# A change to a kernel

A Trainium2 kernel in raw Bass. Each change is traced through the code before it is run; then its result is given, and at the end why.

## The inputs

From the reference program:

~~~python
kernel_name = 'mk_conv_seq_d1_conv_nhwc192_r4_ff4c45'
~~~

The reference program's inputs, by name, type and shape:

~~~text
x: float32 [16, 56, 56, 48]
L0_conv_norm1_g: float32 [48]
L0_conv_norm1_b: float32 [48]
L0_conv_qkv_w: float32 [48, 144]
L0_conv_qkv_b: float32 [144]
L0_conv_rpb_table: float32 [169, 6]
L0_conv_proj_w: float32 [48, 48]
L0_conv_proj_b: float32 [48]
L0_conv_norm2_g: float32 [48]
L0_conv_norm2_b: float32 [48]
L0_conv_fc1_w: float32 [48, 192]
L0_conv_fc1_b: float32 [192]
L0_conv_fc2_w: float32 [192, 48]
L0_conv_fc2_b: float32 [48]
~~~

## The kernel

This version passes the check below. Parts that the changes do not touch are left out, as marked.

~~~python
import numpy as np
import concourse.bass as bass
from concourse import mybir
from contextlib import ExitStack
B, H, W, C = 16, 56, 56, 48
WS, SS, NH = 7, 3, 6
N = WS * WS
HD = C // NH
HID = 4 * C
NWX = W // WS
EPS = 1e-5
UW = 16
UNITS = B * (H // WS) * NWX // UW
EDGE = UNITS - UNITS // (H // WS)
TOK = UW * N
CH = 7
PT = TOK // CH
HALF = TOK // 2
PAIRS = UW // 2
G, HP = 2, 3
GP = 64
AP_ = GP + N
FULL = 128
KQ = 32
KD = HP * HD
MROW = KQ + KD
HEADS = HP * G
LOW = HD * HEADS
ROWS = LOW + HD * HEADS
TROW = ROWS
HL = 2 * C + 1
COLS = HP * N
CP = HD + 1
SX, SWT = 4096.0, 64.0
SQ = 16.0
SB = SQ * SQ
SM = 4096.0
SV = 64.0
SO = 256.0
# ... lines 40 to 52 left out
def exists(u):
    return not isinstance(u, int) or 0 <= u < UNITS
def done(u):
    return min(max(u + 1, 0), UNITS) if isinstance(u, int) else u + 1
def wait(engine, semaphore, value):
    if not (isinstance(value, int) and value <= 0):
        engine.wait_ge(semaphore, value)
def blocks_of(u, par):
    return 8 * HP * (u - par) + 16 * HP
def v_blocks_of(u, par):
    return 8 * 2 * G * (u - par) + 16 * 2 * G
def swin_block_kernel(nc, x, weights, gains, shifts, w2, b2, rpb, headrow_d, grow_d, maskt, ident, onescol, out):
    f32, f16, bf16 = mybir.dt.float32, mybir.dt.float16, mybir.dt.bfloat16
    ALU, ACT, AX = mybir.AluOpType, mybir.ActivationFunctionType, mybir.AxisListType
    ctx = ExitStack()
    with ctx:
        def sb(name, shape, dt, within=ctx):
            return within.enter_context(nc.sbuf_tensor(name, shape, dt))
        def sem(name):
            return ctx.enter_context(nc.semaphore(name))
        xres = sb("xres", [PT, UNITS, CH * C], f32)
        nmean = sb("nmean", [PT, UNITS, CH], f32)
        nmean2 = sb("nmean2", [PT, UNITS, CH], f32)
        sqsum2 = sb("sqsum2", [PT, UNITS, CH], f32)
        xc = [sb(f"xc{i}", [PT, CH, C], f32) for i in range(2)]
        sq = sb("sq", [PT, CH, C], f32)
        ssum = sb("ssum", [PT, CH], f32)
        sqsum = sb("sqsum", [PT, CH], f32)
        var = sb("var", [PT, CH], f32)
# ... lines 82 to 88 stand in the diff
        w2l = sb("w2l", [128, 3, C], f16)
        b2t = sb("b2t", [PT, C], f32)
        b2r = sb("b2r", [1, 2, CH, C], f16)
        ones = sb("ones", [1, FULL], f16)
        idt = sb("idt", [FULL, FULL], f16)
        wide = ctx.enter_context(nc.psum_tensor("banks", [128, 8, 512], f32))
# ... lines 95 to 100 stand in the diff
        s_prep = sem("weights_prepared")
        s_prep_p = sem("shift_products")
        s_link = sem("preparation_chain")
        s_sum = sem("sums_ready")
        s_sqsum = sem("sums_of_squares_ready")
        s_mean = sem("mean_ready")
        s_xc = sem("centred")
        s_sq = sem("squared")
        s_var = sem("variance_ready")
        s_pow = sem("rstd_ready")
# ... lines 111 to 118 stand in the diff
        s_qfull = sem("q_projected")
        s_qhigh = sem("q_high_ready")
        s_qlow = sem("q_low_ready")
        s_vfull = sem("v_projected")
        s_vhigh = sem("v_high_ready")
        s_vlow = sem("v_low_ready")
        s_out = sem("out_projected")
        s_xres = sem("residual_added")
        s_sb = sem("score_operands_ready")
# ... lines 128 to 134 left out
        s_m16 = sem("m16_ready")
        s_mtp = sem("m_transposed")
        s_mT = sem("mT_ready")
        s_mrow = sem("m_rows_written")
        s_st = sem("tscores_full")
        s_exp = sem("probs_ready")
        s_pl = sem("probs_low_ready")
        s_pv = sem("pv_done")
# ... lines 143 to 145 left out
        s_olo = sem("o_low_ready")
        s_otp = sem("o_transposed")
        s_OT = sem("OT_ready")
# ... lines 149 to 177 left out
        def ln_mean_scalar(act, u, n):
            act.wait_ge(s_sum, n)
            nc.scalar.activation(of_unit(nmean, u), ssum[:, :], ACT.Copy, scale=-1.0 / C).then_inc(s_mean, 1)
# ... lines 181 to 193 left out
        def ln_variance_scalar(act, n):
            act.wait_ge(s_pow, n)
            act.wait_ge(s_sqsum, n)
            nc.scalar.activation(var[:, :], sqsum[:, :], ACT.Copy, bias=EPS, scale=1.0 / C).then_inc(s_var, 1)
        def ln_rsqrt(pool, n):
            wait(pool, s_xn, n - 1)
            pool.wait_ge(s_var, n)
            nc.gpsimd.tensor_tensor(rstd[:, :], var[:, :], mhalf[:, :], ALU.pow).then_inc(s_pow, 1)
        def ln_scale(pool, par, n):
            wait(pool, s_xlo, n - 1)
# ... lines 204 to 222 stand in the diff
            return sb(name, shape, dt, actx)
        w32 = sba("w32", [HL, WCOLS], f32)
        wqkv = sba("wqkv", [HL, WF1], f32)
        gain = sba("gain", [2 * C, 2], f32)
        shift = sba("shift", [C, 2, HL], f32)
        w2f = sba("w2f", [128, 3, C], f32)
        wpsum = sba("wpsum", [HL, 1], f32)
        rpb32 = sba("rpb32", [AP_, 2, COLS], f32)
        mask32 = sba("mask32", [AP_, 4, COLS], f32)
        bs_h = sba("bs_h", [AP_, 4, COLS], f16)
        bt_h = sba("bt_h", [AP_, 4, COLS], f16)
# ... lines 234 to 240 stand in the diff
        QAg = [sba(f"QAg{i}", [FULL, UW, G, GP], f16) for i in range(2)]
        KAh = [sba(f"KAh{i}", [FULL, HP, UW, N], f16) for i in range(2)]
        KAg = [sba(f"KAg{i}", [FULL, UW, G, GP], f16) for i in range(2)]
        Qh = [sba(f"Qh{i}", [FULL, 2, HP, UW, N], f16) for i in range(2)]
        Vn = [sba(f"Vn{i}", [FULL, 2, G, PAIRS * HP, CP], f16) for i in range(2)]
        Vb = [sba(f"Vb{i}", [FULL, 2, 2, G, PAIRS * HP * CP], f16) for i in range(2)]
        rowmax = sba("rowmax", [AP_, UW, HP], f32)
        m16 = sba("m16", [AP_, FULL], f16)
        mT = sba("mT", [HP * UW, AP_], f16)
        p32 = [sba(f"p32_{i}", [AP_, HP, 2, GP], f32) for i in range(4)]
        pl = [sba(f"pl{i}", [AP_, HP, 2, GP], f16) for i in range(4)]
        rsum = sba("rsum", [AP_, 2, 4 * HP, G], f32)
        on = sba("on", [AP_, PAIRS, C], f32)
        otok = sba("otok", [AP_, PAIRS, FULL], f16)
        OT = sba("OT", [HL, TOK + FULL - PT], f16)
        xc2 = sba("xc2", [PT, CH, C], f32)
        sq2 = sba("sq2", [PT, CH, C], f32)
# ... lines 258 to 282 left out
        def _(sp):
            def load(u, par):
                wait(sp, s_x[par], 8 * (u - par))
                sp.dma_start(xres[:, bass.ds(u, 1), :], x[bass.ds(u, 1), :, :].rearrange("u p n -> p u n")).then_inc(s_x[par], 16)
            load(0, 0)
            for dst, src in ((w32, weights), (shift, shifts), (gain, gains), (idt, ident)):
                sp.dma_start(dst[:], src).then_inc(s_const, 16)
            load(1, 1)
            for dst, src in ((rpb32[0:PT], rpb[0:PT]), (rpb32[PT:AP_], rpb[PT:AP_]), (mask32[0:PT], maskt[0:PT]),
                             (mask32[PT:AP_], maskt[PT:AP_]), (w2f[:], w2), (b2t[:], b2)):
                sp.dma_start(dst, src).then_inc(s_tabs, 16)
            def step(t, par, late):
                new = 1 - par
                if exists(t - 1):
                    sp.wait_ge(s_mT, done(t - 1))
                    for g in range(G):
                        sp.dma_start(Qh[new][TROW + g:TROW + g + 1, 1, :, :, :].rearrange("o a w n -> o (a w) n"),
                                     mT[:, g * GP:g * GP + N]).then_inc(s_mrow, 16)
                if exists(t + 1):
                    sp.wait_ge(s_klow, 2 * done(t + 1))
                    for hp in range(HP):
                        sp.dma_start(KAh[new][hp:ROWS:HP, hp, :, :], KA[new][hp:ROWS:HP, :, :]).then_inc(s_sb, 16)
                if exists(t):
                    if not exists(t + 1):
                        sp.wait_ge(s_qlow, 2 * done(t))
# ... lines 308 to 319 stand in the diff
                if isinstance(t, int) and t == EDGE + 1:
                    load(t + 6, par)
            attention_phase(sp, step, None, None)
        @block.gpsimd
        def _(pool):
            nc.gpsimd.memset(mhalf[:, :], -0.5).then_inc(s_pow, 1)
            pool.wait_ge(s_pow, 1)
            for k in KAh:
# ... lines 328 to 330 left out
            for k in Vb:
                i = nc.gpsimd.memset(k[:, :, :, :, :], 0.0)
            i.then_inc(s_vz, 1)
            def step(t, par, late):
                def low(u, p):
                    pool.wait_ge(s_exp, PAIRS * u + p + 1)
# ... lines 337 to 363 left out
                if exists(t - 2):
                    pool.wait_ge(s_ohi, done(t - 2))
                    nc.gpsimd.tensor_tensor(otok[:, :, C:2 * C], on[:, :, :], otok[:, :, 0:C],
                                            ALU.subtract).then_inc(s_olo, 1)
# ... lines 368 to 371 left out
        def _(act):
            def step(t, par, late):
                new = 1 - par
                def k_high(j):
                    act.wait_ge(s_kfull, 2 * (t + 1) + j + 1)
                    wait(act, s_klow, 2 * t + j + 1)
                    nc.scalar.activation(KM[:, 8 * j:8 * j + 8, :], lin[:, 0:HALF].rearrange("p (w n) -> p w n", n=N),
                                         ACT.Copy, scale=lorow[:, 0:1]).then_inc(s_khigh, 1)
                def q_high(j):
                    src = (aux, lin)[j][:, 0:HALF].rearrange("p (w n) -> p w n", n=N)
                    act.wait_ge(s_qfull, 2 * (t + 1) + j + 1)
                    if j == 0:
                        wait(act, s_qg, done(t - 1))
                        if exists(t - 1):
                            act.wait_ge(s_tb[new], blocks_of(t - 1, new))
                    nc.scalar.activation(QAB[new][:, 0, 8 * j:8 * j + 8, :], src, ACT.Copy,
                                         scale=SQ / (SX * SWT)).then_inc(s_qhigh, 1)
                def v_high():
# ... lines 390 to 397 stand in the diff
                    wait(act, s_pv, PAIRS * u + p - 3)
                    src = st[p % 2][0:AP_, 0:2 * COLS].rearrange("p (w a n) -> p w a n", w=2, n=N)
                    nc.scalar.activation(p32[p % 4][:, :, :, 0:N].rearrange("p a w n -> p w a n"), src, ACT.Exp,
                                         scale=1.0 / SB).then_inc(s_exp, 1)
                if exists(t - 2):
                    exp(t - 2, 4)
                    exp(t - 2, 5)
                if exists(t + 2):
# ... lines 406 to 408 left out
                if exists(t - 3):
                    act.wait_ge(s_otp, done(t - 3))
                    nc.scalar.activation(OT[:, 0:TOK].rearrange("p (w n) -> p w n", n=N),
                                         psT[0:HL, :].rearrange("p (w n) -> p w n", n=GP)[:, :, 0:N],
                                         ACT.Copy).then_inc(s_OT, 1)
# ... lines 414 to 423 left out
                if exists(t):
                    wait(act, s_st, PAIRS * done(t - 2))
                    act.wait_ge(s_klow, 2 * done(t))
                    nc.scalar.activation(KAg[par][:, :, 0, 0:N], KA[par][:, :, :], ACT.Copy,
                                         scale=grow[:, 0:1]).then_inc(s_kg[0], 1)
                if exists(t + 1):
                    q_high(0)
                if exists(t + 3):
                    ln_mean_scalar(act, t + 3, t + 4)
                if exists(t - 1):
                    exp(t - 1, 0)
                if exists(t):
# ... lines 436 to 452 stand in the diff
                    act.wait_ge(s_norm, 2 * done(t - 2))
                    nc.scalar.activation(otok[:, :, 0:C], on[:, :, :], ACT.Copy).then_inc(s_ohi, 1)
                if exists(t + 1):
                    v_high()
                if exists(t + 3):
                    ln_square(act, new, t + 4)
            def tables():
                act.wait_ge(s_prep, 1)
            attention_phase(act, step, None, tables)
        @block.tensor
        def _(pe):
            pe.wait_ge(s_const, NCONST)
            nc.tensor.matmul(banks[0][0:HL, 0:WF1], shift[:, 0, :], w32[0:C, 0:WF1], start=True, stop=True).then_inc(s_prep_p, 1)
            nc.tensor.matmul(banks[1][0:HL, 0:WP - WF1], shift[:, 1, :], w32[0:C, WF1:WP], start=True, stop=True)\
              .then_inc(s_prep_p, 1)
# ... lines 468 to 479 stand in the diff
                    else:
                        pe.wait_ge(s_klow, 2 * (t + 1) + 1)
                    project(lin, WK, j).then_inc(s_kfull, 1)
                def q_piece(j):
# ... lines 484 to 501 stand in the diff
                    i.then_inc(s_vfull, 1)
                def out_piece():
                    pe.wait_ge(s_OT, done(t - 3))
                    wait(pe, s_qlow, 2 * done(t + 1))
                    if not exists(t + 1):
                        wait(pe, s_xres, done(t - 4))
                    for c in range(CH):
                        tok = OT[:, c * PT:c * PT + FULL]
                        dst = lin[:, c * YW:(c + 1) * YW]
                        nc.tensor.matmul(dst, tok, wh[:, WP:WP + YW], start=True, stop=False)
                        i = nc.tensor.matmul(dst, tok, wl[:, WP:WP + YW], start=False, stop=True)
                    i.then_inc(s_out, 1)
                def bias_pair(bank, table, in_last_strip, p, start):
# ... lines 515 to 517 left out
                    else:
                        src = table[:, kind:kind + 1, :].to_broadcast([AP_, 2, COLS])
                    nc.tensor.matmul(bank[:, 0:2 * COLS].rearrange("p (w n) -> p w n", w=2), idt[0:AP_, :], src,
                                     start=start, stop=False, skip_group_check=True)
                def scores(u, upar, p):
                    bank = sc[:, p % 2, :]
                    if p == 0 and isinstance(u, int) and u == 0:
                        pe.wait_ge(s_prep, 2)
                    if p == 0:
                        pe.wait_ge(s_sb, 16 * HP * done(u))
                        pe.wait_ge(s_qg, done(u))
                    if p % 2 == 0:
                        wait(pe, s_max, PAIRS // 2 * u + p // 2)
                    bias_pair(bank, bs_h, wrapped(u, late), p, True)
                    for w in range(2):
                        i = nc.tensor.matmul(bank[:, w * COLS:(w + 1) * COLS],
                                             QAg[upar][:, 2 * p + w, :, :].rearrange("p g n -> p (g n)"),
                                             KAh[upar][:, :, 2 * p + w, :], start=False, stop=True, skip_group_check=True)
                    i.then_inc(s_s, 1)
                def t_scores(u, upar, p):
# ... lines 538 to 543 left out
                    wait(pe, s_exp, PAIRS * u + p - 1)
# ... lines 545 to 552 left out
                def pv(u, upar, p):
                    pe.wait_ge(s_pl, PAIRS * u + p + 1)
                    if p == 0:
                        pe.wait_ge(s_vb[upar], v_blocks_of(u, upar))
                    if p % 4 == 0:
                        wait(pe, s_norm, 2 * (u - 1) + p // 4 + 1)
                    for hp in range(HP):
                        at = (p % 4 * HP + hp) * 2 * G * CP
                        dst = po[p // 4][:, at:at + 2 * G * CP].rearrange("p (w g d) -> p w g d", w=2, g=G)
                        for k, (pr, level) in enumerate(((p_high(p), 0), (p_high(p), 1), (pl[p % 4], 0))):
                            v = Vb[upar][0:AP_, level, :, :, (p * HP + hp) * CP:(p * HP + hp + 1) * CP]
                            i = nc.tensor.matmul(dst, pr[:, hp, :, :].rearrange("p w n -> p (w n)"), v,
                                                 start=(k == 0), stop=(k == 2))
# ... lines 566 to 585 stand in the diff
                if exists(t - 2):
                    t_scores(t - 2, par, 6)
                    pv(t - 2, par, 3)
                if exists(t):
                    scores(t, par, 2)
                    scores(t, par, 3)
                if exists(t + 1):
                    k_piece(1)
                if exists(t - 2):
                    t_scores(t - 2, par, 7)
                    pv(t - 2, par, 4)
                if exists(t):
                    scores(t, par, 4)
                    scores(t, par, 5)
                if exists(t + 1):
                    q_piece(0)
                if exists(t - 1):
                    t_scores(t - 1, new, 0)
                    t_scores(t - 1, new, 1)
                if exists(t - 2):
                    pv(t - 2, par, 5)
                if exists(t):
                    scores(t, par, 6)
                if exists(t + 1):
                    q_piece(1)
                if exists(t):
                    scores(t, par, 7)
                if exists(t - 2):
                    pv(t - 2, par, 6)
                if exists(t - 1):
# ... lines 616 to 625 stand in the diff
                if exists(t - 3):
                    out_piece()
                if exists(t + 1):
# ... lines 629 to 639 stand in the diff
            attention_phase(pe, step, None, tables)
        @block.vector
        def _(dve):
            chain = [0]
            def link(i):
                chain[0] += 1
                i.then_inc(s_link, 1)
                dve.wait_ge(s_link, chain[0])
# ... lines 648 to 660 stand in the diff
            nc.vector.memset(OT[:, TOK:TOK + FULL - PT], 0.0)
            for k in pl:
                nc.vector.memset(k[:, :, :, N:GP], 1.0)
            nc.vector.memset(m16[:, :], 0.0)
            flat = "p w n -> p (w n)"
            def step(t, par, late):
                new = 1 - par
                def k_low(j):
                    piece = slice(8 * j, 8 * j + 8)
                    dve.wait_ge(s_khigh, 2 * (t + 1) + j + 1)
                    if j == 0:
                        for g in range(G):
                            wait(dve, s_kg[g], done(t - 1))
                        wait(dve, s_sb, 16 * HP * done(t - 1))
                    nc.vector.scalar_tensor_tensor(KA[new][:, piece, :], lin[:, 0:HALF].rearrange("p (w n) -> p w n", n=N),
                                                   SQ / (SX * SWT), KM[:, piece, :], ALU.mult,
                                                   ALU.subtract).then_inc(s_klow, 1)
                def q_low(j):
                    piece = slice(8 * j, 8 * j + 8)
                    dve.wait_ge(s_qhigh, 2 * (t + 1) + j + 1)
                    nc.vector.scalar_tensor_tensor(QAB[new][:, 1, piece, :],
                                                   (aux, lin)[j][:, 0:HALF].rearrange("p (w n) -> p w n", n=N),
                                                   SQ / (SX * SWT), QAB[new][:, 0, piece, :],
# ... lines 684 to 693 stand in the diff
                def rmax(p):
                    dve.wait_ge(s_s, PAIRS * t + p + 2)
                    if p == 0:
                        wait(dve, s_m16, done(t - 1))
                    nc.vector.tensor_reduce(rowmax[:, 2 * p:2 * p + 4, :].rearrange("p (k w) a -> p k (w a)", k=2),
                                            sc[0:AP_, :, 0:2 * COLS].rearrange("p k (a n) -> p k a n", n=N),
                                            AX.X, ALU.max).then_inc(s_max, 1)
                def invert_sums(b):
                    dve.wait_ge(s_pv, PAIRS * (t - 2) + 4 * b + 4)
                    sums = po[b][0:AP_, 0:4 * HP * 2 * G * CP].rearrange("p (a w g d) -> p a w g d", w=2, g=G, d=CP)[:, :, 0, :, HD]
                    nc.vector.reciprocal(rsum[:, b, :, :], sums).then_inc(s_rsum, 1)
                def normalize(b):
                    dve.wait_ge(s_rsum, 2 * (t - 2) + b + 1)
                    for w in range(2):
                        r = slice(w * GP, w * GP + N)
                        o = po[b][r, 0:4 * HP * 2 * G * CP].rearrange("p (a w g d) -> p a w g d", w=2, g=G, d=CP)[:, :, w, :, :]
                        dst = on[r, 4 * b:4 * b + 4, :].rearrange("p a (h g d) -> p (a h) g d", g=G, d=HD)
                        rs = rsum[r, b, :, :]
                        i = nc.vector.tensor_tensor(dst, o[:, :, :, 0:HD], rs.unsqueeze(3).to_broadcast([N, 4 * HP, G, HD]),
                                                    ALU.mult)
                    i.then_inc(s_norm, 1)
# ... lines 715 to 721 stand in the diff
                    rmax(0)
                if exists(t + 1):
                    k_low(0)
                if exists(t):
                    rmax(2)
                if exists(t + 3):
                    dve.wait_ge(s_x[new], 8 * (t + 3 - new) + 16)
                    ln_sum(dve, t + 3, t + 4)
                if exists(t + 1):
# ... lines 731 to 733 left out
                if exists(t):
                    rmax(4)
                if exists(t - 5):
                    dve.wait_ge(s_sq2, done(t - 5))
                    nc.vector.tensor_reduce(of_unit(sqsum2, t - 5), sq2[:, :, :], AX.X, ALU.add).then_inc(s_sqsum2, 1)
                if exists(t - 2):
                    wait(dve, s_olo, done(t - 3))
                    normalize(0)
# ... lines 742 to 748 stand in the diff
                    q_low(1)
                if exists(t - 2):
                    invert_sums(1)
                    normalize(1)
                if exists(t + 1):
                    wait(dve, s_s, PAIRS * done(t - 1))
                    dve.wait_ge(s_qhigh, 2 * done(t + 1))
                    for g in range(G):
                        i = block(QAg[new], QAB[new][:, 0, :, :], g)
                    i.then_inc(s_qg, 1)
                if exists(t):
                    dve.wait_ge(s_max, PAIRS // 2 * done(t))
                    nc.vector.tensor_scalar(m16[:, 0:HP * UW].rearrange("p (a w) -> p a w", a=HP),
                                            rowmax[:, :, :].rearrange("p w a -> p a w"), -1.0 / SM, LOGP * SB / SM,
                                            ALU.mult, ALU.add).then_inc(s_m16, 1)
                if exists(t - 3):
                    dve.wait_ge(s_out, done(t - 3))
                    y = lin[0:PT, 0:CH * YW].rearrange("p (c n) -> p c n", n=YW)
                    nc.vector.scalar_tensor_tensor(of_unit(nmean2, t - 3), y[:, :, C], -1.0 / (SO * SWT * C), of_unit(nmean, t - 3),
                                                   ALU.mult, ALU.add)
                    nc.vector.scalar_tensor_tensor(x_of(t - 3), y[:, :, 0:C], 1.0 / (SO * SWT), x_of(t - 3),
# ... lines 770 to 772 left out
            def prepare_weights():
                dve.wait_ge(s_const, NCONST)
                dve.wait_ge(s_prep_p, 2)
                row = w32[2 * C:HL, :]
                link(nc.vector.tensor_tensor(row[:, 0:WF1], row[:, 0:WF1], banks[0][2 * C:HL, 0:WF1], ALU.add))
                link(nc.vector.tensor_tensor(row[:, WF1:WP], row[:, WF1:WP], banks[1][2 * C:HL, 0:WP - WF1], ALU.add))
                link(nc.vector.tensor_scalar(w32[0:2 * C, 0:WF1], w32[0:2 * C, 0:WF1], gain[:, 0:1], None, ALU.mult))
                link(nc.vector.tensor_scalar(w32[0:2 * C, WF1:WP], w32[0:2 * C, WF1:WP], gain[:, 1:2], None, ALU.mult))
                link(nc.vector.tensor_scalar(w32[:, WQ:WQ + FULL], w32[:, WQ:WQ + FULL], float(HD ** -0.5), None, ALU.mult))
                link(nc.vector.memset(wqkv[:, 0:WV], 0.0))
                nc.vector.memset(wqkv[2 * C:HL, WK + TROW:WK + TROW + G], SM / SQ)
                for j in range(HEADS):
                    at = j % G * KQ + j % HP * HD
                    for half in range(2):
                        first = half * LOW + j
                        nc.vector.tensor_copy(wqkv[:, WQ:WV].rearrange("p (a n) -> p a n", a=2)
                                              [:, :, first:first + HEADS * (HD - 1) + 1:HEADS],
                                              w32[:, WQ:WV].rearrange("p (a n) -> p a n", a=2)[:, :, at:at + HD])
                for g in range(G):
                    i = nc.vector.tensor_copy(wqkv[:, WV + g * HP * HD:WV + (g + 1) * HP * HD].rearrange("p (h d) -> p h d", d=HD),
                                              w32[:, WV:WV + C].rearrange("p (h g d) -> p h g d", g=G, d=HD)[:, :, g, :])
                link(i)
                link(nc.vector.tensor_scalar(wh[:, WQ:WF1], wqkv[:, :], SWT, None, ALU.mult))
                link(nc.vector.scalar_tensor_tensor(wl[:, WQ:WF1], wqkv[:, :], SWT, wh[:, WQ:WF1], ALU.mult, ALU.subtract))
                link(nc.vector.tensor_scalar(wh[:, WF1:WCOLS], w32[:, WF1:WCOLS], SWT, None, ALU.mult))
                link(nc.vector.scalar_tensor_tensor(wl[:, WF1:WCOLS], w32[:, WF1:WCOLS], SWT, wh[:, WF1:WCOLS],
                                                    ALU.mult, ALU.subtract))
                link(nc.vector.tensor_reduce(wpsum[:, :], w32[:, WP:WP + C], AX.X, ALU.add))
                link(nc.vector.tensor_scalar(wh[:, WPS:WPS + 1], wpsum[:, :], SWT, None, ALU.mult))
                link(nc.vector.scalar_tensor_tensor(wl[:, WPS:WPS + 1], wpsum[:, :], SWT, wh[:, WPS:WPS + 1],
                                                    ALU.mult, ALU.subtract))
                link(nc.vector.tensor_reduce(lorow[:, :], idt[:, LOW:ROWS], AX.X, ALU.add))
                link(nc.vector.tensor_scalar(lorow[:, :], lorow[:, :], SQ / (SX * SWT), None, ALU.mult))
                for g in range(G):
                    nc.vector.tensor_reduce(grow[:, g:g + 1], idt[:, g:FULL:G], AX.X, ALU.add)
                dve.wait_ge(s_vz, 1)
                nc.vector.memset(rowmax[:, :, :], 0.0).then_inc(s_prep, 1)
            def prepare_tables():
                dve.wait_ge(s_tabs, NTABS)
                f = "p a n -> p (a n)"
                for k, (hi, lo) in enumerate(((bs_h, None), (bt_h, bt_l))):
                    for a in range(4):
                        both = p32[a][:, :, :, :].rearrange("p a w n -> p (a w n)")[:, 0:COLS]
                        link(nc.vector.tensor_tensor(both, mask32[:, a, :], rpb32[:, k, :], ALU.add))
                        link(nc.vector.tensor_scalar(hi[:, a, :], both, SB, None, ALU.mult))
                        if lo is not None:
                            link(nc.vector.scalar_tensor_tensor(lo[:, a, :], both, SB, hi[:, a, :], ALU.mult, ALU.subtract))
                for k in p32:
                    nc.vector.memset(k[:, :, :, N:GP], 1.0)
                link(nc.vector.tensor_scalar(w2h[:, :, :], w2f[:, :, :], SWT, None, ALU.mult))
                nc.vector.scalar_tensor_tensor(w2l[:, :, :].rearrange(f), w2f[:, :, :].rearrange(f), SWT,
                                               w2h[:, :, :].rearrange(f), ALU.mult, ALU.subtract).then_inc(s_prep, 1)
# ... lines 825 to 831 stand in the diff
        mxn = [sb(f"mxn{i}", [PT, CH, C], f32) for i in range(2)]
        var2 = sb("var2", [PT, UNITS, CH], f32)
        std2 = sb("std2", [PT, UNITS, CH], f32)
        rstd2 = sb("rstd2", [PT, UNITS, CH], f32)
        square2 = sb("square2", [PT, UNITS, CH], f32)
        refined2 = sb("refined2", [PT, UNITS, CH], f32)
        parts = (slice(0, EARLY), slice(EARLY, UNITS))
        def g_high(par):
            return gel[par][:, :, :].bitcast(bf16)[:, :, 1::2]
        def hT_of(par, lo, hi):
            return hT[par][0:HL, :, :].rearrange("p c n -> p (c n)")[:, lo:hi]
# ... lines 843 to 854 left out
        def _(sp):
            def step(t, par):
                def store(half):
                    cols = slice(half * CH * C // 2, (half + 1) * CH * C // 2)
                    sp.dma_start(out[bass.ds(t - 1, 1), :, cols].rearrange("u p n -> p (u n)"),
                                 ybuf[1 - par][:, cols]).then_inc(s_store[1 - par], 16)
                if exists(t - 1):
                    sp.wait_ge(s_yo, done(t - 1))
                    store(0)
                elif exists(t):
                    sp.wait_ge(s_h, 3 * done(t))
                if exists(t + 2):
                    sp.wait_ge(s_mlo, done(t + 2))
                if exists(t - 1):
                    store(1)
                if exists(t + 2):
                    sp.dma_start_transpose(hT[par][:, :, :], htok[par][:, :, :].rearrange("p c n -> p (c n)"))\
                      .then_inc(s_hT[par], 16)
            mlp_phase(sp, step)
            for par in range(2):
                sp.wait_ge(s_store[par], 32 * UNITS // 2)
        @block.gpsimd
        def _(pool):
            def step(t, par):
# ... lines 879 to 882 left out
                if exists(t + 3):
# ... lines 884 to 886 left out
                    elif u == 0:
# ... lines 888 to 894 left out
        def _(act):
            def step(t, par):
                def gelu(k):
                    act.wait_ge(s_h, 3 * t + k + 1)
                    hb = banks[3 * par + k]
# ... lines 900 to 902 left out
                    nc.scalar.activation(gel[par][:, k, 0:cols], hb[:, 0:cols], ACT.Gelu,
                                         scale=1.0 / (SX * SWT)).then_inc(s_g, 1)
                if isinstance(t, int) and t == 0:
                    act.wait_ge(s_pads, 2)
                if exists(t + 2):
# ... lines 908 to 910 left out
                    nc.scalar.activation(htok[par][:, :, 0:C], mxn[par][:, :, :], ACT.Copy, scale=SX).then_inc(s_mhi, 1)
# ... lines 912 to 922 left out
        def _(pe):
            def step(t, par):
                if exists(t):
                    pe.wait_ge(s_hT[par], hT_landed(t, par))
                    wait(pe, s_g, 3 * (t - 1))
                    for k in range(2):
                        lo, hi = (0, HTOK) if k == 0 else (HTOK, TOK)
                        dst = banks[3 * par + k][:, 0:hi - lo]
                        nc.tensor.matmul(dst, wh[:, WF1:WF1 + FULL], hT_of(par, lo, hi), start=True, stop=False)
                        nc.tensor.matmul(dst, wl[:, WF1:WF1 + FULL], hT_of(par, lo, hi), start=False, stop=True).then_inc(s_h, 1)
                    for k in range(2):
                        lo, hi = (0, HTOK) if k == 0 else (HTOK, TOK)
                        col = WF1B + k * FULL
                        for m, wt in enumerate((wh, wl)):
                            i = nc.tensor.matmul(banks[3 * par + 2][:, 0:hi - lo], wt[:, col:col + FULL], hT_of(par, lo, hi),
                                                 start=(k == 0 and m == 0), stop=(k == 1 and m == 1), skip_group_check=True)
                    i.then_inc(s_h, 1)
                if exists(t - 1):
                    pe.wait_ge(s_gl, 3 * t)
                    wait(pe, s_yo, t - 2)
                    y = banks[7 - par][:, 0:CH * C]
# ... lines 944 to 947 left out
                    for c in range(CH):
                        k, at = c // 4, (c % 4) * PT
                        dst = banks[7 - par][:, c * C:(c + 1) * C]
# ... lines 951 to 958 left out
        def _(dve):
            chain = [0]
            def link(i):
                chain[0] += 1
                i.then_inc(s_newton, 1)
                dve.wait_ge(s_newton, chain[0])
            for part in parts:
                nc.vector.tensor_scalar(var2[:, part, :], sqsum2[:, part, :], 1.0 / C, EPS, ALU.mult, ALU.add).then_inc(s_var2, 1)
            for k, part in enumerate(parts):
                dve.wait_ge(s_std2, k + 1)
                link(nc.vector.reciprocal(rstd2[:, part, :], std2[:, part, :]))
                link(nc.vector.tensor_tensor(square2[:, part, :], rstd2[:, part, :], rstd2[:, part, :], ALU.mult))
                link(nc.vector.scalar_tensor_tensor(square2[:, part, :], square2[:, part, :], -0.5, var2[:, part, :],
# ... lines 972 to 979 stand in the diff
            dve.wait_ge(s_pads, 1)
            nc.vector.scalar_tensor_tensor(b2r[:, 1, :, :], b2, SWT, b2r[:, 0, :, :], ALU.mult, ALU.subtract)
            for k in (*gel, *gl):
                i = nc.vector.memset(k[:, :, :], 0.0)
            i.then_inc(s_pads, 1)
            def step(t, par):
                def split(k):
                    dve.wait_ge(s_g, 3 * t + k + 1)
# ... lines 988 to 992 left out
                if exists(t + 2):
                    dve.wait_ge(s_mhi, done(t + 2))
                    nc.vector.scalar_tensor_tensor(htok[par][:, :, C:2 * C], mxn[par][:, :, :], SX, htok[par][:, :, 0:C],
# ... lines 996 to 1000 left out
                if exists(t - 1):
                    dve.wait_ge(s_y, done(t - 1))
                    wait(dve, s_store[1 - par], 16 * (t - 1 - (1 - par)))
                    nc.vector.scalar_tensor_tensor(ybuf[1 - par][:, :].rearrange("p (c n) -> p c n", n=C),
                                                   banks[7 - par][0:PT, 0:CH * C].rearrange("p (c n) -> p c n", n=C),
# ... lines 1006 to 1015 left out
def _weights(qkv_w, qkv_b, proj_w, proj_b, fc1_w, fc1_b):
# ... lines 1017 to 1019 left out
    w = np.zeros((HL, WCOLS), np.float32)
    for k, at in enumerate((WQ, WK)):
        cols = qkv[:, k * C:(k + 1) * C].reshape(HL, HP, G, HD)
        for quadrant in range(4):
            c = at + quadrant * KQ
            w[:, c:c + KD] = cols[:, :, quadrant % 2, :].reshape(HL, KD)
# ... lines 1026 to 1033 left out
def _position_bias(table):
# ... lines 1035 to 1037 left out
    out = np.zeros((AP_, 2, HP, N), np.float32)
    for g in range(G):
        for hp in range(HP):
            m = table[:, 2 * hp + g][at]
            out[g * GP:g * GP + N, 0, hp] = m
            out[g * GP:g * GP + N, 1, hp] = m.T
    return out.reshape(AP_, 2, COLS)
def _window_mask():
    out = np.zeros((AP_, 4, HP, N), np.float32)
    i = np.arange(N)
    for kind in range(4):
# ... lines 1049 to 1052 left out
        for g in range(G):
            out[g * GP:g * GP + N, kind] = m[:, None, :]
    return out.reshape(AP_, 4, COLS)
def kernel(**inputs):
# ... lines 1057 to 1059 left out
    shifts = np.zeros((C, 2, HL), np.float32)
# ... lines 1061 to 1063 left out
    headrow = np.zeros((FULL, HP), np.float32)
    grow = np.zeros((FULL, G), np.float32)
    for quadrant in range(4):
        for hp in range(HP):
            headrow[quadrant * KQ + hp * HD:quadrant * KQ + (hp + 1) * HD, hp] = 1.0
# ... lines 1069 to 1075 left out
    onescol = np.zeros((2, AP_, 2, PAIRS, HP, G, CP), np.float16)
    for g in range(G):
        onescol[0, g * GP:g * GP + N, :, :, :, g, HD] = SV / SO
    arrays = {
# ... lines 1080 to 1090 left out
        "onescol": onescol.reshape(2, AP_, 2, PAIRS, HP, G * CP),
# ... lines 1092 to 1099 left out
~~~

## The check

Each version is built for the chip and then run in the instruction-level simulator with its race detector on. The run must end, and the outputs must be finite and agree with the reference within bounds. A version can fail by a data race, a semaphore race, a deadlock, NaN or inf, wrong values, a read of memory that it has not written, or a refusal by the build. The simulator fills memory that was never written with NaN and refuses most reads of bytes that still belong to an earlier tile.

## Change 1, to the kernel above

~~~diff
--- before.py
+++ after.py
@@ -82,7 +82,7 @@
         rstd = sb("rstd", [PT, CH], f32)
         mhalf = sb("mhalf", [PT, CH], f32)
         xn = sb("xn", [PT, CH, C], f32)
-        xtok = sb("xtok", [PT, CH, FULL], f16)
+        xtok = [sb(f"xtok{i}", [PT, CH, FULL], f16) for i in range(2)]
         wh = sb("wh", [HL, WCOLS + 1], f16)
         wl = sb("wl", [HL, WCOLS + 1], f16)
         w2h = sb("w2h", [128, 3, C], f16)
@@ -95,6 +95,7 @@
         banks = [wide[:, i, :] for i in range(8)]
         lin, sc, st, po, aux = banks[0], wide[:, 1:3, :], banks[3:5], banks[5:7], banks[7]
         psT = aux.bitcast(f16)
+        psM = banks[3].bitcast(f16)[:, 2 * FULL * 3:2 * FULL * 3 + AP_]
         s_x = [sem(f"x_loaded{i}") for i in range(2)]
         s_const = sem("weights_loaded")
         s_tabs = sem("tables_loaded")
@@ -111,8 +112,7 @@
         s_xn = sem("normalized")
         s_xhi = sem("x_high_ready")
         s_xlo = sem("x_low_ready")
-        s_xtp = sem("x_transposed")
-        s_xT = sem("xT_ready")
+        s_xT = [sem(f"x_transposed{i}") for i in range(2)]
         s_kfull = sem("k_projected")
         s_khigh = sem("k_high_ready")
         s_klow = sem("k_low_ready")
@@ -204,19 +204,17 @@
             pool.wait_ge(s_pow, n + 1)
             nc.gpsimd.tensor_tensor(xn[:, :, :], xc[par][:, :, :], rstd[:, :].unsqueeze(2).to_broadcast([PT, CH, C]),
                                     ALU.mult).then_inc(s_xn, 1)
-        def ln_high(act, n):
+        def landed(u, par):
+            return 8 * (u - par) + 16
+        def ln_high(act, u, par, n):
             act.wait_ge(s_xn, n)
-            wait(act, s_xtp, n - 1)
-            nc.scalar.activation(xtok[:, :, 0:C], xn[:, :, :], ACT.Copy, scale=SX).then_inc(s_xhi, 1)
-        def ln_low(dve, n):
+            if exists(u - 2):
+                act.wait_ge(s_xT[par], landed(u - 2, par))
+            nc.scalar.activation(xtok[par][:, :, 0:C], xn[:, :, :], ACT.Copy, scale=SX).then_inc(s_xhi, 1)
+        def ln_low(dve, par, n):
             dve.wait_ge(s_xhi, n)
-            nc.vector.scalar_tensor_tensor(xtok[:, :, C:2 * C], xn[:, :, :], SX, xtok[:, :, 0:C],
+            nc.vector.scalar_tensor_tensor(xtok[par][:, :, C:2 * C], xn[:, :, :], SX, xtok[par][:, :, 0:C],
                                            ALU.mult, ALU.subtract).then_inc(s_xlo, 1)
-        def x_transposes(pe, n):
-            pe.wait_ge(s_xlo, n)
-            for c in range(CH):
-                i = nc.tensor.transpose(psT[:, c * PT:(c + 1) * PT], xtok[:, c, :], idt[0:PT, 0:PT])
-            i.then_inc(s_xtp, 1)
         actx = ExitStack()
         ctx.enter_context(actx)
         def sba(name, shape, dt):
@@ -234,7 +232,7 @@
         bt_l = sba("bt_l", [AP_, 4, COLS], f16)
         lorow = sba("lorow", [FULL, 1], f32)
         grow = sba("grow", [FULL, G], f32)
-        xT = [sba(f"xT{i}", [HL, UW, GP], f16) for i in range(2)]
+        xT = [sba(f"xT{i}", [FULL, TOK + FULL - 2 * N], f16) for i in range(2)]
         QAB = [sba(f"QAB{i}", [FULL, 2, UW, N], f16) for i in range(2)]
         KA = [sba(f"KA{i}", [FULL, UW, N], f16) for i in range(2)]
         KM = sba("KM", [FULL, UW, N], f16)
@@ -308,12 +306,20 @@
                         sp.wait_ge(s_vlow, done(t))
                     wait(sp, s_st, PAIRS * done(t - 2))
                     for hp in range(HP):
+                        if hp == HP - 1 and exists(t + 2):
+                            sp.wait_ge(s_xlo, t + 3)
                         sp.dma_start(Qh[par][hp:ROWS:HP, :, hp, :, :], QAB[par][hp:ROWS:HP, :, :, :]).then_inc(s_tb[par], 16)
+                elif exists(t + 2):
+                    sp.wait_ge(s_xlo, t + 3)
+                if exists(t + 2):
+                    sp.dma_start_transpose(xT[par][:, 0:TOK].rearrange("p (c n) -> p c n", n=PT),
+                                           xtok[par][:, :, :].rearrange("p c n -> p (c n)")).then_inc(s_xT[par], 16)
+                if exists(t):
                     wait(sp, s_pv, PAIRS * done(t - 2))
                     for w in range(2):
                         for g in range(G):
-                            sp.dma_start(Vb[par][g * GP:(g + 1) * GP, :, w, g, :],
-                                         Vn[par][w * GP:(w + 1) * GP, :, g, :, :].rearrange("p l a d -> p l (a d)"))\
+                            sp.dma_start(Vb[par][g * GP:g * GP + N, :, w, g, :],
+                                         Vn[par][w * N:(w + 1) * N, :, g, :, :].rearrange("p l a d -> p l (a d)"))\
                               .then_inc(s_vb[par], 16)
                 if exists(t + 5) and not late:
                     load(t + 5, new)
@@ -390,8 +396,8 @@
                     act.wait_ge(s_vfull, done(t + 1))
                     if exists(t - 1):
                         act.wait_ge(s_vb[new], v_blocks_of(t - 1, new))
-                    nc.scalar.activation(Vn[new][:, 0, :, :, 0:HD].rearrange("p g a d -> p (g a) d"),
-                                         aux[:, 0:PAIRS * C].rearrange("p (a d) -> p a d", d=HD), ACT.Copy,
+                    nc.scalar.activation(Vn[new][0:2 * N, 0, :, :, 0:HD].rearrange("p g a d -> p (g a) d"),
+                                         aux[0:2 * N, 0:PAIRS * C].rearrange("p (a d) -> p a d", d=HD), ACT.Copy,
                                          scale=SV / (SX * SWT)).then_inc(s_vhigh, 1)
                 def exp(u, p):
                     act.wait_ge(s_st, PAIRS * u + p + 1)
@@ -436,17 +442,13 @@
                     nc.scalar.activation(KAg[par][:, :, 1, 0:N], KA[par][:, :, :], ACT.Copy,
                                          scale=grow[:, 1:2]).then_inc(s_kg[1], 1)
                 if exists(t + 2):
-                    ln_high(act, t + 3)
+                    ln_high(act, t + 2, par, t + 3)
                 if exists(t - 1):
                     exp(t - 1, 1)
                 if exists(t + 1):
                     q_high(1)
                 if exists(t - 1):
                     exp(t - 1, 2)
-                if exists(t + 2):
-                    act.wait_ge(s_xtp, done(t + 2))
-                    nc.scalar.activation(xT[par][:, :, 0:N], psT[0:HL, 0:TOK].rearrange("p (w n) -> p w n", n=N),
-                                         ACT.Copy).then_inc(s_xT, 1)
                 if exists(t - 1):
                     exp(t - 1, 3)
                 if exists(t - 2):
@@ -468,12 +470,12 @@
             def step(t, par, late):
                 new = 1 - par
                 def project(bank, col, j):
-                    tok = xT[new][:, 8 * j:8 * j + 8, 0:N]
+                    tok = xT[new][0:HL, j * HALF:(j + 1) * HALF]
                     nc.tensor.matmul(bank[:, 0:HALF], wh[:, col:col + FULL], tok, start=True, stop=False)
                     return nc.tensor.matmul(bank[:, 0:HALF], wl[:, col:col + FULL], tok, start=False, stop=True)
                 def k_piece(j):
                     if j == 0:
-                        pe.wait_ge(s_xT, done(t + 1))
+                        pe.wait_ge(s_xT[new], landed(t + 1, new))
                         wait(pe, s_xres, done(t - 4))
                         if not exists(t - 4):
                             wait(pe, s_qlow, 2 * done(t))
@@ -484,18 +486,14 @@
                     if j == 0:
                         wait(pe, s_OT, done(t - 3))
                         if not exists(t - 3):
-                            wait(pe, s_mT, done(t - 1))
                             wait(pe, s_vlow, done(t))
                     else:
                         pe.wait_ge(s_klow, 2 * (t + 1) + 2)
                     project((aux, lin)[j], WQ, j).then_inc(s_qfull, 1)
                 def v_piece():
-                    if exists(t + 2):
-                        pe.wait_ge(s_xT, done(t + 2))
-                    else:
-                        pe.wait_ge(s_qlow, 2 * (t + 1) + 1)
+                    pe.wait_ge(s_qlow, 2 * (t + 1) + 1)
                     for p in range(PAIRS):
-                        tok = xT[new][:, 2 * p:2 * p + 2, :].rearrange("p w n -> p (w n)")
+                        tok = xT[new][0:HL, 2 * p * N:2 * p * N + FULL]
                         dst = aux[:, 0:PAIRS * C].rearrange("p (g a n) -> p g a n", g=G, n=HP * HD)[:, :, p, :]
                         nc.tensor.matmul(dst, tok, wh[:, WV:WV + C].rearrange("p (g n) -> p g n", g=G), start=True, stop=False)
                         i = nc.tensor.matmul(dst, tok, wl[:, WV:WV + C].rearrange("p (g n) -> p g n", g=G), start=False, stop=True)
@@ -566,20 +564,17 @@
                     i.then_inc(s_pv, 1)
                 if exists(t - 1):
                     pe.wait_ge(s_m16, done(t - 1))
+                    nc.tensor.transpose(psM, m16[:, :], idt[0:AP_, 0:AP_]).then_inc(s_mtp, 1)
+                if exists(t + 1):
+                    k_piece(0)
+                if exists(t):
+                    scores(t, par, 1)
+                if exists(t - 3):
+                    pe.wait_ge(s_olo, done(t - 3))
                     if exists(t):
                         pe.wait_ge(s_vlow, done(t))
                     else:
                         wait(pe, s_OT, done(t - 4))
-                    nc.tensor.transpose(psT[:, 0:AP_], m16[:, :], idt[0:AP_, 0:AP_]).then_inc(s_mtp, 1)
-                if exists(t + 1):
-                    k_piece(0)
-                if exists(t):
-                    scores(t, par, 1)
-                if exists(t - 3):
-                    pe.wait_ge(s_olo, done(t - 3))
-                    wait(pe, s_mT, done(t - 1))
-                    if not exists(t - 1):
-                        wait(pe, s_OT, done(t - 4))
                     for k in range(PAIRS):
                         i = nc.tensor.transpose(psT[:, k * FULL:k * FULL + AP_], otok[:, k, :], idt[0:AP_, 0:AP_])
                     i.then_inc(s_otp, 1)
@@ -616,10 +611,6 @@
                     t_scores(t - 1, new, 2)
                 if exists(t - 2):
                     pv(t - 2, par, 7)
-                if exists(t + 2):
-                    if exists(t + 1):
-                        pe.wait_ge(s_qlow, 2 * (t + 1) + 1)
-                    x_transposes(pe, t + 3)
                 if exists(t - 1):
                     t_scores(t - 1, new, 3)
                     pv(t - 1, new, 0)
@@ -629,11 +620,11 @@
                     v_piece()
                 if exists(t - 1):
                     t_scores(t - 1, new, 4)
-                if exists(t + 1):
-                    scores(t + 1, new, 0)
-                if exists(t - 1):
                     t_scores(t - 1, new, 5)
                     pv(t - 1, new, 1)
+                if exists(t + 1):
+                    scores(t + 1, new, 0)
+                if exists(t - 1):
                     pv(t - 1, new, 2)
             def tables():
                 pe.wait_ge(s_prep, 1)
@@ -648,13 +639,13 @@
             for k in (*QAg, *KAg):
                 nc.vector.memset(k[:, :, :, :], 0.0)
             for k in xT:
-                nc.vector.memset(k[:, :, :], 0.0)
+                nc.vector.memset(k[:, TOK:TOK + FULL - 2 * N], 0.0)
             for k in Vn:
-                link(nc.vector.memset(k[:, :, :, :, HD:CP], 0.0))
-                for w in range(2):
-                    nc.vector.memset(k[w * GP:w * GP + N, 0, :, :, HD:CP], SV / SO)
-            nc.vector.memset(xtok[:, :, 2 * C:HL], SX)
-            nc.vector.memset(xtok[:, :, HL:FULL], 0.0)
+                nc.vector.memset(k[:, 1, :, :, HD:CP], 0.0)
+                nc.vector.memset(k[:, 0, :, :, HD:CP], SV / SO)
+            for k in xtok:
+                nc.vector.memset(k[:, :, 2 * C:HL], SX)
+                nc.vector.memset(k[:, :, HL:FULL], 0.0)
             nc.vector.memset(otok[:, :, 2 * C:HL], SO)
             nc.vector.memset(otok[:, :, HL:FULL], 0.0)
             nc.vector.memset(on[:, :, :], 0.0)
@@ -684,10 +675,10 @@
                                                    ALU.mult, ALU.subtract).then_inc(s_qlow, 1)
                 def v_low():
                     dve.wait_ge(s_vhigh, done(t + 1))
-                    nc.vector.scalar_tensor_tensor(Vn[new][:, 1, :, :, 0:HD].rearrange("p g a d -> p (g a) d"),
-                                                   aux[:, 0:PAIRS * C].rearrange("p (a d) -> p a d", d=HD),
+                    nc.vector.scalar_tensor_tensor(Vn[new][0:2 * N, 1, :, :, 0:HD].rearrange("p g a d -> p (g a) d"),
+                                                   aux[0:2 * N, 0:PAIRS * C].rearrange("p (a d) -> p a d", d=HD),
                                                    SV / (SX * SWT),
-                                                   Vn[new][:, 0, :, :, 0:HD].rearrange("p g a d -> p (g a) d"),
+                                                   Vn[new][0:2 * N, 0, :, :, 0:HD].rearrange("p g a d -> p (g a) d"),
                                                    ALU.mult, ALU.subtract).then_inc(s_vlow, 1)
                 def block(dst, src, g):
                     return nc.vector.tensor_scalar(dst[:, :, g, 0:N], src, grow[:, g:g + 1], None, ALU.mult)
@@ -715,7 +706,7 @@
                 if exists(t - 1):
                     dve.wait_ge(s_mtp, done(t - 1))
                     wait(dve, s_mrow, 16 * G * done(t - 2))
-                    nc.vector.tensor_copy(mT[:, :], psT[0:HP * UW, 0:AP_]).then_inc(s_mT, 1)
+                    nc.vector.tensor_copy(mT[:, :], psM[0:HP * UW, :]).then_inc(s_mT, 1)
                 if exists(t + 2):
                     ln_sum_squares(dve, t + 3)
                 if exists(t):
@@ -742,7 +733,7 @@
                 if exists(t + 1):
                     q_low(0)
                 if exists(t + 2):
-                    ln_low(dve, t + 3)
+                    ln_low(dve, par, t + 3)
                 if exists(t):
                     rmax(6)
                 if exists(t + 1):
@@ -825,7 +816,7 @@
             attention_phase(dve, step, prepare_weights, prepare_tables)
         actx.close()
         hT = [sb(f"hT{i}", [FULL, CH, PT], f16) for i in range(2)]
-        htok = [xtok, sb("htok", [PT, CH, FULL], f16)]
+        htok = xtok
         gel = [sb(f"gel{i}", [128, 3, GW], f32) for i in range(2)]
         gl = [sb(f"gl{i}", [128, 3, GW], f16) for i in range(2)]
         ybuf = [sb(f"ybuf{i}", [PT, CH * C], f32) for i in range(2)]
@@ -972,8 +963,6 @@
                                                     ALU.mult, ALU.mult))
                 nc.vector.scalar_tensor_tensor(refined2[:, part, :], square2[:, part, :], 1.5, rstd2[:, part, :],
                                                ALU.add, ALU.mult).then_inc(s_rstd2, 1)
-            nc.vector.memset(htok[1][:, :, 2 * C:HL], SX)
-            nc.vector.memset(htok[1][:, :, HL:FULL], 0.0)
             nc.vector.memset(ones[:, :], 1.0)
             b2 = b2t[0:1, :].unsqueeze(1).to_broadcast([1, CH, C])
             nc.vector.tensor_scalar(b2r[:, 0, :, :], b2, SWT, None, ALU.mult).then_inc(s_pads, 1)
~~~

### Trace

1. The diff, in order.
 - `xtok` becomes two [112, 7, 128] f16 buffers.
 - `psM` is new: f16 columns 768 to 880 of `banks[3]`.
 - `s_xtp` and the single `s_xT` become `s_xT[2]`, counted by DMA.
 - `ln_high` and `ln_low` index `xtok[par]`; `x_transposes` goes.
 - `xT` becomes [128, 814].
 - The sync queue gains an `s_xlo` wait and `dma_start_transpose`; the `Vb` DMAs move N rows per head group.
 - `v_high` and `v_low` use rows 0:98.
 - The ScalarE copy into `xT` goes.
 - `project` and `v_piece` slice the flat `xT`, with changed waits.
 - The `m16` transpose goes to `psM`; the `s_vlow` wait moves to the `otok` transposes.
 - `scores(t + 1, new, 0)` moves after `pv(t - 1, new, 1)`.
 - Memsets change, `mT` is copied from `psM`, and `htok = xtok`.

2. Shapes. PT = 112, TOK = 784, N = 49, HALF = 392. The transpose takes [112, 7*128] to [128, 7, 112], the same form as the MLP phase's `hT`. `v_piece` at p = 7 reads columns 686:814, exactly the width of `xT`. Columns 784:814 come from the VectorE memset. Output rows 98 to 127 of `aux` are garbage, but both copies read `aux[0:2 * N]`. All bytes have writers.

3. Does `Vb` hold unwritten rows? The pool memsets every `Vb` to 0.0 before `s_vz`. The DMAs now write rows g*64 to g*64+48, and the gap rows 49:64 stay zero. In `Vn` the two memsets address different levels, so the dropped `link` guards no overlap. This closes.

4. Does the transpose overwrite `xT[par]` while unit t's projections read it? At step t it writes unit t+2. Normally the sync queue has first passed `sp.wait_ge(s_klow, 2 * done(t + 1))`. The projections behind that count come after `v_piece` of unit t on TensorE, whose matmuls complete in program order. For t = -2 and t = -1 no older unit of that parity exists. This hazard is ordered.

5. Counts: `landed(0, 0)` = 16, `landed(2, 0)` = 32, `landed(1, 1)` = 16; one transpose adds 16 to its parity. `k_piece(0)` waits for `landed(t + 1, new)`, and `ln_high` waits for `landed(u - 2, par)` before reusing `xtok[par]`. The next increment of a parity requires `s_xlo` two units on, which follows those waits. There is no semaphore race here. All transposes are issued from one queue, so the two-stream corruption in the Trainium skill's DMA page does not arise.

6. Could the new sync wait block? At step t, `s_xlo >= t + 3` needs `ln_low`, which follows `q_low(0)` of unit t+1. That needs `xT` of unit t+1 (transposed in step t-1) and the key pieces. `t_scores(t - 1, new, 0)` needs the `mT` rows, which the same queue issued before this wait. `q_high(0)` needs `s_tb[new]` of unit t-1, issued a step earlier. No cycle appears.

7. The `aux` bank. In step t TensorE writes the `otok` transposes, then query piece 0, then values. The first waits for `s_vlow >= done(t)`, the second for `s_OT`, the third for `s_qlow >= 2(t+1)+1`. With the `m16` transpose gone from this bank, the removed `s_mT` waits are not needed there. When unit t does not exist, `s_OT` of t-4 covers the bank.

8. The new use of bank 3. `st` is `banks[3:5]`, so even pairs of `t_scores` use `banks[3]`, fp32 columns 0:294. `psM` lies at fp32 columns 384 onward. The bytes are disjoint, but the bank is the same and both cover the lower quadrants. The Trainium skill's PSUM page says a TensorE write and another engine's access to one bank and quadrant collide even at disjoint columns, so order is needed.

9. Is the `psM` write ordered after ScalarE's reads of bank 3? Take t = 2. Near the end of step 1 TensorE runs `t_scores(0, 0, 4)` into bank 3, `t_scores(0, 0, 5)`, `pv` 1, `scores(2, 0, 0)` and `pv` 2. `t_scores` 5 waits for `s_exp >= 4`, covering `exp` 0 to 3; `pv` 2 needs `s_pl >= 3`. Step 2 then begins with `pe.wait_ge(s_m16, done(t - 1))` and `nc.tensor.transpose(psM, ...)`. `exp(0, 4)`, the read of bank 3, stands at the start of ScalarE's step 2, after `v_high` and `ln_square`.

10. Does `s_m16 >= 2` imply `exp(0, 4)`? VectorE issues `m16` at step 1 after `rmax`, `q_low`, `normalize` and `block`. Its waits concern unit 1's scores, unit 2's queries and older units; none depends on unit 0's fifth exponential. The only such wait, `s_exp >= PAIRS * u + p - 1` = 5, belongs to `t_scores(0, 0, 6)`, which follows the transpose on TensorE. Nothing printed orders the `psM` write against that ScalarE read.

11. The other direction: VectorE copies `psM` to `mT` after `s_mtp`. TensorE may meanwhile reach `t_scores(t - 2, par, 6)`, writing bank 3. Its printed wait is on `s_exp` only; the rest of its body is left out. The old code had `m16` in `aux` and waited for `s_mT` before the next write to that bank. The removed waits now have no shown counterpart on bank 3. The intervening key piece, scores and `otok` transposes give time but no order. Reuse of `psM` itself is ordered, because the next `m16` follows the `mT` copy on VectorE.

12. MLP phase: both `xtok` buffers keep the constant columns 96:128 from the attention memsets, since the copies write only 0:96. Dropping the `htok[1]` memsets is safe.

13. Weighing. The DMA transpose, the row packing and the `aux` order hold. The fault is sharing bank 3: a transpose and an `exp` read overlap without a wait, and the `mT` copy adds a second suspect pair. The values would be right if only bytes counted, so the remaining doubt is whether the overlap is met or judged by bank. The forecast is a PSUM bank conflict, counted as a data race.

Verdict before the run: it fails with a data race (chance of passing: 36 in 100).

### Result

The version failed with a data race.

~~~text
PsumBankConflict: PSUM bank conflict (core 0): PE WRITE(banks) and the earlier Activation READ(banks) both use PSUM bank 3, partitions 0-31, and nothing orders them: the earlier instruction is Activation instruction #42 and engine PE is only synchronized with Activation instructions through #39.
Prior Instruction I-1140 : ACT Activation wait:S[pv_done]>=1 out=[dt.float32@p32_0_set:[[384, 113], [64, 2], [128, 3], [1, 49]]] in=[dt.float32@banks_set+1536:[[4096, 113], [1, 294]], 0, 0.00390625, 0] func=ActivationFunctionType.Exp  update:S[probs_ready]++1
Current Instruction I-2376 :  PE Matmult wait:S[m16_ready]>=2 out=[dt.float16@banks_set+3840:[[8192, 128], [1, 113]]] in=[dt.float16@idt_set:[[128, 113], [1, 113]], dt.float16@m16_set:[[128, 113], [1, 128]]] start_tensor_calc=True stop_tensor_calc=True is_transpose=True tile_size=(128, 128) tile_position=(0, 0)  update:S[m_transposed]++1
~~~

## Trying a fix

Steps 9 and 10 found this: PE #I-2376 is the `psM` transpose at `s_m16 >= 2`; Activation #42, I-1140, is `exp(0, 4)`, while PE is ordered only through #39. Step 11 names the reverse slip, the `mT` copy against `t_scores` 6, mended here too.

~~~diff
--- before.py
+++ after.py
@@ -565,4 +565,5 @@
                 if exists(t - 1):
                     pe.wait_ge(s_m16, done(t - 1))
+                    wait(pe, s_exp, PAIRS * (t - 2) + 5)
                     nc.tensor.transpose(psM, m16[:, :], idt[0:AP_, 0:AP_]).then_inc(s_mtp, 1)
                 if exists(t + 1):
@@ -580,4 +581,5 @@
                     i.then_inc(s_otp, 1)
                 if exists(t - 2):
+                    wait(pe, s_mT, done(t - 1))
                     t_scores(t - 2, par, 6)
                     pv(t - 2, par, 3)
~~~

The first wait covers `exp(t - 2, 4)`, whose scores and `pv` 0 precede it on TensorE, so no cycle arises. At t = 1 its value is -3 and is skipped. The second orders the `mT` copy, at the head of VectorE's step, before `t_scores` 6. Each count rises on one engine in order. For t = 1 `t_scores` 0 likely waits for the `mT` rows, and `scores(t, par, 2)` before it waits on `s_max` for `rmax(0)`, which follows the `mT` copy on VectorE. A fault hidden later in the run is the main risk. Chance of passing: 85 in 100.

The patched version passed the check.

The pass bears out the `exp` order; no run tested the `s_mT` hunk alone. The patched version was not run on a chip. The patch cures the fault and keeps the whole change, but TensorE now holds `k_piece(0)` and `scores(t, par, 1)` behind `exp(t - 2, 4)`, and `t_scores` 6 behind the `mT` copy. The order at t = 1 does not rest on left-out lines of `t_scores`: the printed wait on `s_max` in `scores(t, par, 2)` is for `rmax(0)`, which follows the `mT` copy on VectorE.

## Why change 1 failed

The rule that decides is order per bank and quadrant, not per byte. By the Trainium skill's PSUM page, a run on the chip would go wrong if the two overlap: a TensorE write and a ScalarE read in one bank and quadrant raise `PSUM_COLLISION` even at disjoint columns. Before the change the transpose went to `psT` in `aux`, behind `s_vlow`, and `s_mT` held back the next write to that bank.

The trace in hindsight. The forecast was right. Steps 8 to 10 decided it.

Step 10 lists "`normalize`" among the work before `m16` in step 1; there t - 2 = -1, so it does not run. It also calls `s_exp >= 5` in `t_scores(0, 0, 6)` "The only such wait"; the pool's `low(0, 4)` waits for `PAIRS * u + p + 1`, also 5. Its list of VectorE's waits leaves out newer units: `ln_low` waits for unit 3, and `ln_sum` follows a wait for the load of unit 4. Neither needs `exp(0, 4)`. None of this changes the finding.

Steps 9 to 11 rest partly on left-out lines of `t_scores`; the message settles the missing order for the `exp` pair and that the check judges by bank. Step 11's `mT` pair was never reported by a run: the failing run stopped at the first pair, and the patched version already holds the `s_mT` wait.

To carry over. When a PSUM temporary moves into spare columns of a bank used by another pipeline, check that the temporary's write and its read are each ordered against the other engines' accesses to that bank in the same quadrants, before and after; disjoint columns give no protection.
